# A change to a kernel

A Trainium2 kernel in raw Bass. Each change is traced through the code before it is run; then its result is given, and at the end why.

## The kernel

This version passes the check below. Parts that the changes do not touch are left out, as marked.

~~~python
from contextlib import ExitStack
import concourse.bass as bass
from concourse import mybir
ALU = mybir.AluOpType
ACT = mybir.ActivationFunctionType
AX = mybir.AxisListType
F32 = mybir.dt.float32
F16 = mybir.dt.float16
U32 = mybir.dt.uint32
P = 128
HEADS = 16
DH = 64
# ... lines 13 to 16 left out
WF_BITS = 13
FLOOR = 1e-15
def flamingo_layer(nc, x, ctx_in, g_xattn, g_ffn, wq, wk, wv, wo, bo, ffn_w, ffn_b, logits, u, out):
    B, SQ, D = x.shape
    _, J, CD = ctx_in.shape
    ID = HEADS * DH
    HJ = HEADS * J
    NOPS = ffn_w.shape[0]
    KT = D // P
    CT = CD // P
    HP = ID // P
    BJ = B * J
    NQ = SQ // P
    NC = -(-HJ // P)
    PW = 2 * J
    BODY = (NC - 1) * P
    TAIL = HJ - BODY
    TH = TAIL // 2
    LOW = NC * P
# ... lines 36 to 39 left out
    BANKS = [(h, min(h + HB, HEADS)) for h in range(0, HEADS, HB)]
# ... lines 41 to 43 left out
    assert B == 4 and D == 512 and len(BANKS) == 3
    with ExitStack() as stack:
        def sb(name, shape, dt=F32):
            return stack.enter_context(nc.sbuf_tensor(name, shape, dt))
        def sem(name):
            return stack.enter_context(nc.semaphore(name))
        class Carve:
            def __init__(self, base):
                self.base, self.at = base, 0
# ... lines 53 to 70 stand in the diff
        assert c.at <= 3 * SLOT_WORDS
# ... lines 72 to 90 stand in the diff
        wqT = c.take(HP * D).rearrange("p (h n) -> p h n", h=HP)
# ... lines 92 to 107 stand in the diff
        cst = sb("cst", [P, 32])
        stats = sb("stats", [P, 64])
        red = sb("red", [P, 64])
        VV, WO, KK, WQ, WF = range(5)
        FROM = [0, 5, 8, 13, 16]
        PARTS = [4, 2, 4, 2, 1]
        amax, top, pow2, rcp = red[:, 20:25], red[:, 25:30], red[:, 30:35], red[:, 35:40]
        scale_v, scale_q, scale_f, back_o = red[:, 40:41], red[:, 41:42], red[:, 42:43], red[:, 43:44]
# ... lines 116 to 120 left out
        gates, gate_in = cst[:, 4:6], cst[:, 6:8]
        neg_half, eps = cst[:, 8:9], cst[:, 9:10]
        rsum = cst[:, 16:32]
        bn1, mv1, rstd1, ve1 = stats[:, 0:6], stats[:, 6:8], stats[:, 8:9], stats[:, 9:10]
        bn2, mv2, rstd2, ve2 = stats[:, 12:18], stats[:, 18:20], stats[:, 20:21], stats[:, 21:22]
        mx, sums = stats[:, 24:40], stats[:, 40:56]
# ... lines 127 to 134 stand in the diff
        ctxT_done, ctxT_copied = sem("ctxT_done"), sem("ctxT_copied")
        v_done, v_copied, v_scaled, v_scaled_end = sem("v_done"), sem("v_copied"), sem("v_scaled"), sem("v_scaled_end")
        k_done, k_copied = sem("k_done"), sem("k_copied")
        parts_ready, amax_ready, amax_spread, pow_step = (
            [sem(f"{w}{m}") for m in range(5)] for w in ("parts_ready", "amax_ready", "amax_spread", "pow_step"))
        scale_v_ready, scale_q_ready, scale_f_ready = sem("scale_v_ready"), sem("scale_q_ready"), sem("scale_f_ready")
        wqT_done, wqT_even, wqT_odd = sem("wqT_done"), sem("wqT_even"), sem("wqT_odd")
        wf_scaled, wf_hi, wf_lo = sem("wf_scaled"), sem("wf_hi"), sem("wf_lo")
        a_done, a_hi, a_lo = sem("a_done"), sem("a_hi"), sem("a_lo")
        vwT_done, vwT_hi, vwT_tail, vwT_lo = sem("vwT_done"), sem("vwT_hi"), sem("vwT_tail"), sem("vwT_lo")
        v_staged, v_stage_hi, v_stage_lo = sem("v_staged"), sem("v_stage_hi"), sem("v_stage_lo")
        k_staged, k_stage_hi, k_stage_lo = sem("k_staged"), sem("k_stage_hi"), sem("k_stage_lo")
        vw_turned = [sem(f"vw_turned{t}") for t in range(KT)]
# ... lines 148 to 154 stand in the diff
            sem("x_stats"), sem("x_var"), sem("ve1_ready"), sem("x_rstd"), sem("xn_ready"), sem("res_ready"))
        x_hi, x_lo, xT_turned = sem("x_hi"), sem("x_lo"), sem("xT_turned")
        s_done, mx_ready, shifted, exp_done = sem("s_done"), sem("mx_ready"), sem("shifted"), sem("exp_done")
        sum_ready, rsum_ready, p_ready, p_hi, p_lo, pT_turned, pad_zeroed = (
            sem("sum_ready"), sem("rsum_ready"), sem("p_ready"), sem("p_hi"), sem("p_lo"), sem("pT_turned"), sem("pad_zeroed"))
        p_tail, pT_parts = sem("p_tail"), [sem(f"pT_part{i}") for i in range(3)]
        o_done, x2_ready, x2_stats, x2_var, ve2_ready, x2_rstd, x2n_ready, x2b_ready = (
            sem("o_done"), sem("x2_ready"), sem("x2_stats"), sem("x2_var"), sem("ve2_ready"), sem("x2_rstd"), sem("x2n_ready"), sem("x2b_ready"))
        x2_hi, x2_lo, x2T_turned, f_done, out_ready = (
            sem("x2_hi"), sem("x2_lo"), sem("x2T_turned"), sem("f_done"), sem("out_ready"))
# ... lines 165 to 167 left out
        def valid(q):
            return not isinstance(q, int) or 0 <= q < NQ
        def nth(q, b, per=1):
            return q * (B * per) + b * per
        def positive(q, b, back):
            return not isinstance(q, int) or q * B + b - back >= 0
        def is_last(q, b):
            return isinstance(q, int) and q * B + b == NT - 1
        def is_first(q, b):
            return isinstance(q, int) and (q, b) == (0, 0)
# ... lines 178 to 189 left out
        def steps(eng, step):
            for n in range(FIRST):
                step(*tile(0, 0, n))
            with eng.Fori(FIRST // B, FIRST // B + LOOPS) as q:
                for n in range(B):
                    step(*tile(q, FIRST % B, n))
            for n in range(FIRST + LOOPS * B, NT + 3):
                step(*tile(0, 0, n))
        UNITS = KT * HP
        V_BANKS = [0, 4, 2]
        A_BANKS = [6, 2, 0, 4]
# ... lines 201 to 206 stand in the diff
            return u % STAGED_EACH == STAGED_EACH - 1
        def staged_before(u):
            return u // STAGED_EACH
        def highs_after(u):
            return u + 1 - staged_before(u + 1)
        def lows_after(u):
            return highs_after(u) + (u + 1) // HP * (LOWS - 1)
        def pair_banks(first):
            return banks[:, first:first + 2, 0:BJ].rearrange("p e (b j) -> p e b j", b=B)
        def pair_of_stage(stage):
            return stage.rearrange("p e (b j) -> p e b j", b=B)
        def pair_of_heads(cols):
            return cols.rearrange("p b (e j) -> p e b j", e=2)
        def one_bank(first, e, start, stop):
            return banks[:, first + e, 0:BJ].rearrange("p (b j) -> p b j", b=B)[:, :, start:stop]
# ... lines 222 to 226 left out
        def _(sp):
# ... lines 228 to 230 left out
            for n in range(2):
                cols = slice(n * ID // 2, (n + 1) * ID // 2)
                sp.dma_start(wv_raw[:, :, cols], wv.rearrange("(k p) n -> p k n", p=P)[:, :, cols]).then_inc(wv_loaded[n], 16)
            for n in range(2):
                rows = slice(n * HP // 2, (n + 1) * HP // 2)
                sp.dma_start(wo_raw[:, rows, :], wo.rearrange("(h p) n -> p h n", p=P)[:, rows, :]).then_inc(wo_loaded[n], 16)
            for n in range(2):
                cols = slice(n * ID // 2, (n + 1) * ID // 2)
                sp.dma_start(wk_raw[:, :, cols], wk.rearrange("(k p) n -> p k n", p=P)[:, :, cols]).then_inc(wk_loaded[n], 16)
            sp.wait_ge(idx_ready, 1)
            op = sp.value_load(pick_idx[0:1, 0:1], min_val=0, max_val=NOPS - 1)
            sp.dma_start(wf_raw, ffn_w[bass.ds(op, 1), :, :].rearrange("o (k p) n -> p (o k) n", p=P)).then_inc(wf_loaded, 16)
# ... lines 243 to 248 stand in the diff
            def turn_x(q1, b1):
                due(x_lo, nth(q1, b1) + 1)
                if positive(q1, b1, 2):
                    due(s_done, nth(q1, b1, len(BANKS)) - len(BANKS))
# ... lines 253 to 283 stand in the diff
                q3, b3 = tile(q, b, -3)
                ql, bl = tile(q, b, 3)
                def store():
                    sp.wait_ge(out_ready, nth(q3, b3) + 1)
                    sp.dma_start(out[b3, bass.ds(q3 * P, P), :], outb[:, b3 % 2, :]).then_inc(out_stored[b3 % 2], 16)
                if valid(q3) and valid(q):
                    store()
                if valid(q2):
                    if positive(q2, b2, 1) and not is_last(q2, b2):
# ... lines 293 to 305 left out
                if valid(q):
# ... lines 307 to 312 left out
                    for piece in early:
                        for s, half_ready in enumerate((p_hi, p_lo)):
                            due(half_ready, pieces_done(q, b, piece))
                            sp.dma_start_transpose(turned[:, s * NC:s * NC + EARLY, :],
                                                   ps[:, s * LOW:s * LOW + EARLY * P]).then_inc(pT_parts[s], 16)
                    due(p_tail, nth(q, b) + 1)
                    if early:
                        sp.dma_start_transpose(turned[:, EARLY:NC, :], ps[:, EARLY * P:LOW]).then_inc(pT_parts[2], 16)
# ... lines 321 to 326 stand in the diff
        @block.gpsimd
        def _(pool):
            nc.gpsimd.memset(ident[:, :], 0.0).then_inc(ident_zero, 1)
            pool.wait_ge(ident_zero, 1)
            nc.gpsimd.affine_select(out=ident[:, :], in_=ident[:, :], compare_op=ALU.not_equal, fill=1.0, base=0,
                                    pattern=[[-1, P]], channel_multiplier=1).then_inc(ident_ready, 1)
            pool.dma_start(gate_in[:, 0:1], g_xattn.rearrange("(a n) -> a n", a=1).to_broadcast([P, 1])).then_inc(gates_loaded, 16)
            pool.dma_start(gate_in[:, 1:2], g_ffn.rearrange("(a n) -> a n", a=1).to_broadcast([P, 1])).then_inc(gates_loaded, 16)
# ... lines 335 to 338 left out
            def x_scale(q1, b1):
                pool.wait_ge(x_var, nth(q1, b1) + 1)
                nc.gpsimd.tensor_tensor(ve1, mv1[:, 1:2], eps, ALU.add).then_inc(ve1_ready, 1)
                pool.wait_ge(ve1_ready, nth(q1, b1) + 1)
                nc.gpsimd.tensor_tensor(rstd1, ve1, neg_half, ALU.pow).then_inc(x_rstd, 1)
# ... lines 344 to 412 stand in the diff
                    nc.gpsimd.tensor_tensor(res[:, b2, :], res[:, b2, :], bias[:, 1, :], ALU.add).then_inc(x2b_ready, 1)
            steps(pool, step)
        @block.scalar
        def _(act):
            for b in range(B):
                act.wait_ge(ctxT_done, b + 1)
                nc.scalar.copy(ctxT[:, :, b * J:(b + 1) * J],
                               banks[:, b, 0:CT * J].rearrange("p (k n) -> p k n", k=CT)).then_inc(ctxT_copied, 1)
            act.wait_ge(small_loaded, 32)
# ... lines 422 to 438 left out
            def copy_k(h):
                act.wait_ge(k_done, h + 2)
                nc.scalar.copy(kT[:, h:h + 2, :], banks[:, k_bank(h):k_bank(h) + 2, 0:BJ]).then_inc(k_copied, 1)
# ... lines 442 to 444 left out
            copy_k(0)
            def value_high(t, h):
                u = t * HP + h
                act.wait_ge(vwT_done, 2 * (u + 1))
                if staged(u):
                    n = staged_before(u)
                    if n >= 2:
# ... lines 452 to 482 stand in the diff
                        if n:
# ... lines 484 to 493 stand in the diff
                q1, b1 = tile(q, b, 1)
                q2, b2 = tile(q, b, -2)
                if valid(q2):
                    act.wait_ge(x2n_ready, nth(q2, b2) + 1)
                    if positive(q2, b2, 1):
                        act.wait_ge(x2T_turned, nth(q2, b2, 16))
                    nc.scalar.activation(x2s[:, 0, :], x2n, ACT.Copy, scale=2.0 ** XN_BITS).then_inc(x2_hi, 1)
                first = is_first(q, b)
                if valid(q):
                    exponentials(q, b, 0)
                if valid(q1) and not first:
                    x_high(q1, b1)
                if valid(q):
                    exponentials(q, b, 1)
                    exponentials(q, b, 2)
                    *_, last = pieces(q, b)
                    for piece in pieces(q, b):
                        probs_high(q, b, piece)
# ... lines 512 to 517 stand in the diff
                act.wait_ge(shifted, nth(q, b, NB) + k + 1)
                nc.scalar.activation(probs[:, cols], probs[:, cols], ACT.Exp, scale=exp_scale).then_inc(exp_done, 1)
            def probs_high(q, b, piece):
                h0, h1 = heads_of(piece)
                act.wait_ge(p_ready, pieces_done(q, b, piece))
                if piece[0] == 0 and positive(q, b, 1):
                    act.wait_ge(pT_turned, nth(q, b, 16))
                    if isinstance(q, int) and (q, b) == (0, 1):
# ... lines 526 to 533 left out
        def _(dve):
# ... lines 535 to 540 left out
            nc.vector.tensor_scalar(pick[0:1, 56:64], shifted_logits, pick[0:1, 33:34], None, ALU.subtract).then_inc(pick_step, 1)
            dve.wait_ge(pick_step, 7)
            nc.vector.tensor_tensor(pick[0:1, 64:72], pick[0:1, 56:64], pick[0:1, 48:56], ALU.subtract).then_inc(pick_step, 1)
# ... lines 544 to 546 left out
            nc.vector.max_index(pick_idx[0:1, :], pick[0:1, 72:80], pick[0:1, 64:72]).then_inc(idx_ready, 1)
            def part(m, n, data):
                return nc.vector.tensor_reduce(part_of(m, n), data, AX.XY, ALU.max, apply_absolute_value=True).then_inc(parts_ready[m], 1)
# ... lines 550 to 571 stand in the diff
            def value_part(n):
                dve.wait_ge(v_copied, n + 1)
                part(VV, n, vT[:, 2 * n:2 * n + 2, :])
            def key_part(n):
                dve.wait_ge(k_copied, n + 1)
                part(KK, n, kT[:, 2 * n:2 * n + 2, :])
# ... lines 578 to 591 left out
            nc.vector.scalar_tensor_tensor(out=scale_v, in0=rcp[:, VV:VV + 1], scalar=2.0 ** FOLD_BITS, in1=rcp[:, WO:WO + 1],
                                           op0=ALU.mult, op1=ALU.mult).then_inc(scale_v_ready, 1)
            dve.wait_ge(scale_v_ready, 1)
            for h0, h1 in ((0, 2), (2, 5)):
                nc.vector.tensor_scalar(vT[:, h0:h1, :], vT[:, h0:h1, :], scale_v, None, ALU.mult).then_inc(v_scaled, 1)
            def value_low(t, h):
                u = t * HP + h
                if staged(u):
                    return
                first = V_BANKS[u % 3]
# ... lines 602 to 633 stand in the diff
                        power_of_two(KK, 6)
                        power_of_two(WQ, 7)
                        dve.wait_ge(pow_step[KK], 3)
                        dve.wait_ge(pow_step[WQ], 3)
# ... lines 638 to 657 stand in the diff
                        dve.wait_ge(x_stats, 1)
                        x_variance()
                    if v == 4:
# ... lines 661 to 664 left out
                        x_moments(0, 1)
                    if v == 9:
                        dve.wait_ge(x_stats, 2)
# ... lines 668 to 674 stand in the diff
                                           in1=pow2[:, WQ:WQ + 1], op0=ALU.mult, op1=ALU.mult).then_inc(exp_scale_ready, 1)
            nc.vector.scalar_tensor_tensor(out=back_o, in0=pow2[:, VV:VV + 1], scalar=back * 2.0 ** -PROB_BITS,
                                           in1=pow2[:, WO:WO + 1], op0=ALU.mult, op1=ALU.mult).then_inc(o_scale_ready, 1)
            dve.wait_ge(gate_ready, 1)
            nc.vector.scalar_tensor_tensor(out=f_scale, in0=pow2[:, WF:WF + 1], scalar=2.0 ** (-WF_BITS - XN_BITS),
                                           in1=gates[:, 1:2], op0=ALU.mult, op1=ALU.mult).then_inc(f_scale_ready, 1)
            dve.wait_ge(o_scale_ready, 1)
            nc.vector.tensor_tensor(o_scale, back_o, gates[:, 0:1], ALU.mult).then_inc(o_scale_ready, 1)
# ... lines 683 to 685 left out
            def step(q, b):
                q1, b1 = tile(q, b, 1)
# ... lines 688 to 690 left out
                def maxima(k):
                    h0, h1 = BANKS[k]
                    dve.wait_ge(s_done, nth(q, b, NB) + k + 1)
                    nc.vector.reduce_max(mx[:, h0:h1], by_head(s_ps[b % 2][:, k, 0:(h1 - h0) * J]), AX.X).then_inc(mx_ready, 1)
                def shift(k):
                    h0, h1 = BANKS[k]
# ... lines 697 to 699 left out
                def softmax(piece):
                    h0, h1 = heads_of(piece)
# ... lines 702 to 710 left out
                def probs_low(piece):
                    h0, h1 = heads_of(piece)
# ... lines 713 to 783 left out
        def _(pe):
# ... lines 785 to 790 left out
            for b in range(B):
                for k in range(CT):
                    mm = nc.tensor.transpose(banks[:, b, k * J:(k + 1) * J], ctx_raw[:, b, k * P:(k + 1) * P], ident[0:J, 0:J])
                mm.then_inc(ctxT_done, 1)
            pe.wait_ge(ctxT_copied, B)
            for h in range(HP):
                if h % (HP // 2) == 0:
                    pe.wait_ge(wv_loaded[h // (HP // 2)], 16)
                for k in range(CT):
# ... lines 800 to 808 stand in the diff
                if h == 2:
                    pe.wait_ge(v_copied, HP // 2)
                if h >= 4 and h % 2 == 0:
                    pe.wait_ge(k_copied, h // 2)
                for k in range(CT):
                    mm = nc.tensor.matmul(banks[:, k_bank(h), 0:BJ], wk_raw[:, k, h * P:(h + 1) * P], ctxT[:, k, :],
                                          start=k == 0, stop=k == CT - 1)
                mm.then_inc(k_done, 1)
# ... lines 817 to 841 left out
            for t in range(KT):
                for h in range(HP):
# ... lines 844 to 846 left out
                    if u == 0:
                        pe.wait_ge(v_scaled, 1)
                        pe.wait_ge(pow_step[VV], 1)
                    if u == 1:
                        pe.wait_ge(pow_step[WO], 1)
                    if u == 2:
                        pe.wait_ge(v_scaled, 2)
                        pe.wait_ge(k_copied, 1)
# ... lines 855 to 875 stand in the diff
                        if h == 6:
                            pe.wait_ge(pow_step[WQ], 1)
                            query_turned(1)
# ... lines 879 to 887 stand in the diff
                    else:
                        key_bank_free(v - 4)
                    unit(A_BANKS[v % 4], wqT, kT, k, h, a_done)
            def keys_folded():
                pe.wait_ge(a_lo, highs_after(UNITS - 1))
                pe.wait_ge(k_stage_lo, staged_before(UNITS))
            def scores(q, b):
                pe.wait_ge(xT_turned, nth(q, b, 16) + 16)
                for n, (h0, h1) in enumerate(BANKS):
                    if positive(q, b, 2):
                        pe.wait_ge(shifted, nth(q, b, len(BANKS)) + n + 1 - 2 * len(BANKS))
                    else:
# ... lines 900 to 906 stand in the diff
                turned = probs_place(q, b)
                turns = 16 if not positive(q, b, 1) else 32
                if early:
# ... lines 910 to 913 left out
                if positive(q, b, 1):
# ... lines 915 to 968 left out
~~~

## The check

Each version is built for the chip and then run in the instruction-level simulator with its race detector on. The run must end, and the outputs must be finite and agree with the reference within bounds. A version can fail by a data race, a semaphore race, a deadlock, NaN or inf, wrong values, a read of memory that it has not written, or a refusal by the build. The simulator fills memory that was never written with NaN and refuses most reads of bytes that still belong to an earlier tile.

## Change 1, to the kernel above

~~~diff
--- before.py
+++ after.py
@@ -53,18 +53,35 @@
             def take(self, words):
                 self.at += words
                 return self.base[:, self.at - words:self.at]
-        A_WORDS = KT * B * HJ
+        A_WORDS = B * HJ
         SLOT_WORDS = B * KEYS // 2
-        fold_area = sb("fold_area", [P, KT * SLOT_WORDS])
-        a_split = fold_area[:, 0:A_WORDS].bitcast(F16).rearrange("p (k s b n) -> p k s b n", s=2, k=KT, b=B)
-        slots = fold_area[:, :].bitcast(F16).rearrange("p (t b n) -> p t b n", t=KT, b=B)
-        wf_raw = fold_area[:, (KT - 1) * SLOT_WORDS:(KT - 1) * SLOT_WORDS + KT * D].rearrange("p (k n) -> p k n", k=KT)
+        assert HP * D <= A_WORDS
+        fold_area = sb("fold_area", [P, (KT - 1) * SLOT_WORDS + A_WORDS])
+        def folded(k):
+            return fold_area[:, k * SLOT_WORDS:k * SLOT_WORDS + A_WORDS].bitcast(F16).rearrange("p (s b n) -> p s b n", s=2, b=B)
+        a_split = [folded(k) for k in range(KT)]
+        wo_raw = fold_area[:, (KT - 1) * SLOT_WORDS:(KT - 1) * SLOT_WORDS + HP * D].rearrange("p (h n) -> p h n", h=HP)
+        last_slot = sb("last_slot", [P, SLOT_WORDS])
+        c = Carve(last_slot)
+        res = c.take(4 * D).rearrange("p (r n) -> p r n", r=4)
+        outb = c.take(2 * D).rearrange("p (r n) -> p r n", r=2)
+        bias = c.take(2 * D).rearrange("p (k n) -> p k n", k=2)
+        x2T = c.take(D).bitcast(F16).rearrange("p (s k n) -> p s k n", s=2, k=KT)
+        x2n = c.take(D)
+        assert c.at <= SLOT_WORDS
+        wf_again = last_slot[:, 2 * D:6 * D].rearrange("p (k n) -> p k n", k=KT)
+        def slot(t):
+            words = last_slot[:, :] if t == KT - 1 else fold_area[:, t * SLOT_WORDS:(t + 1) * SLOT_WORDS]
+            return words.bitcast(F16).rearrange("p (b n) -> p b n", b=B)
+        slots = [slot(t) for t in range(KT)]
         vw_area = sb("vw_area", [P, KT * SLOT_WORDS])
         vw = vw_area[:, :].bitcast(F16).rearrange("p (t b c n) -> p t b c n", t=KT, b=B, n=P)
         c = Carve(vw_area)
         wv_raw = c.take(CT * ID).rearrange("p (k n) -> p k n", k=CT)
         ctx_raw = c.take(B * CD)[0:J, :].rearrange("p (b n) -> p b n", b=B)
         assert c.at <= SLOT_WORDS
+        c.at = SLOT_WORDS
+        wf_raw = c.take(KT * D).rearrange("p (k n) -> p k n", k=KT)
         c.at = 2 * SLOT_WORDS
         wk_raw = c.take(CT * ID).rearrange("p (k n) -> p k n", k=CT)
         ctxT = c.take(CT * BJ).rearrange("p (k n) -> p k n", k=CT)
@@ -72,19 +89,18 @@
         c.at = 3 * SLOT_WORDS
         wq_raw = c.take(KT * ID).rearrange("p (k n) -> p k n", k=KT)
         assert c.at <= 4 * SLOT_WORDS
-        early = sb("early", [P, HP * D + HP * BJ])
+        early = sb("early", [P, 8 * D])
         c = Carve(early)
-        wo_raw = c.take(HP * D).rearrange("p (h n) -> p h n", h=HP)
+        xs = c.take(D).bitcast(F16).rearrange("p (s n) -> p s n", s=2)
+        xin = c.take(4 * D).rearrange("p (r n) -> p r n", r=4)
+        xT = c.take(2 * D).bitcast(F16).rearrange("p (r s k n) -> p r s k n", r=2, s=2, k=KT)
+        xn = c.take(D)
+        c.at = 3 * D
         vT = c.take(HP * BJ).rearrange("p (h n) -> p h n", h=HP)
-        c = Carve(early)
-        xin = c.take(2 * D).rearrange("p (r n) -> p r n", r=2)
-        xn = c.take(D)
-        xs = c.take(D).bitcast(F16).rearrange("p (s n) -> p s n", s=2)
-        xT = c.take(2 * D).bitcast(F16).rearrange("p (r s k n) -> p r s k n", r=2, s=2, k=KT)
-        res = c.take(4 * D).rearrange("p (r n) -> p r n", r=4)
-        bias = c.take(2 * D).rearrange("p (k n) -> p k n", k=2)
-        assert c.at <= HP * D + HP * BJ
-        k_stage = res[:, 2:4, :].rearrange("p r n -> p (r n)")[:, 0:2 * BJ].rearrange("p (e n) -> p e n", e=2)
+        assert c.at <= 8 * D
+        c.at = 3 * D
+        k_stage = c.take(2 * BJ).rearrange("p (e n) -> p e n", e=2)
+        assert c.at <= 5 * D
         late = sb("late", [P, HP * D + HP * BJ])
         c = Carve(late)
         kT = c.take(HP * BJ).rearrange("p (h n) -> p h n", h=HP)
@@ -92,16 +108,13 @@
         c.at -= 4 * BJ
         v_stage = c.take(4 * BJ).rearrange("p (r e n) -> p r e n", r=2, e=2)
         c = Carve(late)
-        x2n = c.take(D)
         x2s = c.take(D).bitcast(F16).rearrange("p (s n) -> p s n", s=2)
-        x2T = c.take(D).bitcast(F16).rearrange("p (s k n) -> p s k n", s=2, k=KT)
-        outb = c.take(2 * D).rearrange("p (r n) -> p r n", r=2)
         probs = c.take(HJ)
         ps = c.take(KEYS // 2).bitcast(F16)
         pT = c.take(KEYS // 2).bitcast(F16).rearrange("p (c n) -> p c n", n=P)
+        wf_split = c.take(KT * D).bitcast(F16).rearrange("p (s k n) -> p s k n", s=2, k=KT)
         assert c.at <= HP * D + HP * BJ
         pT_last = fold_area[:, 0:KEYS // 2].bitcast(F16).rearrange("p (c n) -> p c n", n=P)
-        wf_split = sb("wf_split", [P, KT * D])[:, :].bitcast(F16).rearrange("p (s k n) -> p s k n", s=2, k=KT)
         ident = sb("ident", [P, P])
         pick_area = sb("pick_area", [P, 88])
         pick, pick_idx = pick_area[0:1, 0:80], pick_area[0:1, 80:88].bitcast(U32)
@@ -127,8 +140,8 @@
         banks = stack.enter_context(nc.psum_tensor("banks", [P, 8, 512], F32))
         s_ps = [banks[:, 0:3, :], banks[:, 5:8, :]]
         o_ps, f_ps = banks[:, 3, :], banks[:, 4, :]
-        ctx_loaded, wf_loaded, small_loaded, gates_loaded, bias_loaded = (
-            sem("ctx_loaded"), sem("wf_loaded"), sem("small_loaded"), sem("gates_loaded"), sem("bias_loaded"))
+        ctx_loaded, wf_loaded, small_loaded, gates_loaded, bias_loaded, wf_reloaded = (
+            sem("ctx_loaded"), sem("wf_loaded"), sem("small_loaded"), sem("gates_loaded"), sem("bias_loaded"), sem("wf_reloaded"))
         wv_loaded, wo_loaded, wq_loaded, wk_loaded = ([sem(f"{w}_loaded{n}") for n in range(2)] for w in ("wv", "wo", "wq", "wk"))
         ident_zero, ident_ready, floor_set, consts_set, pads_set = (
             sem("ident_zero"), sem("ident_ready"), sem("floor_set"), sem("consts_set"), sem("pads_set"))
@@ -148,7 +161,7 @@
         pick_step, idx_ready, gate_ready = sem("pick_step"), sem("idx_ready"), sem("gate_ready")
         exp_scale_ready, o_scale_ready, f_scale_ready, bias_ready = (
             sem("exp_scale_ready"), sem("o_scale_ready"), sem("f_scale_ready"), sem("bias_ready"))
-        x_loaded = [sem(f"x_loaded{r}") for r in range(2)]
+        x_loaded = [sem(f"x_loaded{r}") for r in range(B)]
         turn_due = sem("turn_due")
         out_stored = [sem(f"out_stored{r}") for r in range(2)]
         x_stats, x_var, ve1_ready, x_rstd, xn_ready, res_ready = (
@@ -201,6 +214,8 @@
         WQ_BANKS = [6, 7, 2, 3, 0, 1, 4, 5]
         LOWS = 4
         STAGED_EACH = 5
+        K_AFTER = [(1, 1), (1, 6), (2, 3)]
+        K_ORDER = [*range(KT - 2), KT - 1, KT - 2]
         def k_bank(h):
             return 2 + h if h < 2 else 6 + h % 2
         def staged(u):
@@ -243,6 +258,8 @@
             for n in range(2):
                 rows = slice(n * KT // 2, (n + 1) * KT // 2)
                 sp.dma_start(wq_raw[:, rows, :], wq.rearrange("(k p) n -> p k n", p=P)[:, rows, :]).then_inc(wq_loaded[n], 16)
+            for r in range(2):
+                sp.dma_start(xin[:, r, :], x[r, 0:P, :]).then_inc(x_loaded[r], 16)
             def due(semaphore, count):
                 sp.wait_ge(semaphore, count)
                 sp.sem_inc(turn_due, 1)
@@ -253,31 +270,40 @@
                 sp.dma_start_transpose(xT[:, b1 % 2].rearrange("p s k n -> p (s k) n"),
                                        xs.rearrange("p s n -> p (s n)")).then_inc(xT_turned, 16)
             def load_x(ql, bl):
-                sp.wait_ge(res_ready, nth(ql, bl) - 1)
-                sp.dma_start(xin[:, bl % 2, :], x[bl, bass.ds(ql * P, P), :]).then_inc(x_loaded[bl % 2], 16)
+                if positive(ql, bl, 4):
+                    sp.wait_ge(res_ready, nth(ql, bl) - 3)
+                else:
+                    sp.wait_ge(k_stage_lo, staged_before(UNITS))
+                sp.dma_start(xin[:, bl, :], x[bl, bass.ds(ql * P, P), :]).then_inc(x_loaded[bl], 16)
             def turn_values(t):
-                sp.wait_ge(pads_set, 1 if t < KT - 1 else 2)
+                sp.wait_ge(pads_set, KT)
                 sp.wait_ge(vwT_tail, t + 1)
                 sp.wait_ge(vwT_lo, lows_after((t + 1) * HP - 1))
                 sp.wait_ge(v_stage_lo, staged_before((t + 1) * HP))
                 if t == 0:
                     sp.wait_ge(v_done, HP)
                     sp.wait_ge(ctxT_done, B)
+                if t == 1:
+                    sp.wait_ge(parts_ready[WF], 1)
                 if t == 2:
                     sp.wait_ge(k_done, HP)
                 if t == 3:
                     sp.wait_ge(wqT_done, HP)
                     sp.wait_ge(parts_ready[WQ], 2)
                 for b in range(B):
-                    sp.dma_start_transpose(vw[:, t, b, :, :], slots[:, t, b, :]).then_inc(vw_turned[t], 16)
-            for t in range(KT - 1):
-                turn_values(t)
+                    sp.dma_start_transpose(vw[:, t, b, :, :], slots[t][:, b, :]).then_inc(vw_turned[t], 16)
+            turn_values(0)
+            turn_values(1)
             sp.wait_ge(vwT_done, 2 * UNITS)
-            sp.dma_start(bias[:, 0, :], bo.rearrange("(a n) -> a n", a=1).to_broadcast([P, D])).then_inc(bias_loaded, 16)
-            sp.dma_start(bias[:, 1, :], ffn_b[bass.ds(op, 1), :].to_broadcast([P, D])).then_inc(bias_loaded, 16)
-            turn_values(KT - 1)
             turn_x(0, 0)
+            turn_values(2)
             turn_x(0, 1)
+            turn_values(3)
+            def load_late():
+                sp.wait_ge(vw_turned[KT - 1], 16 * B)
+                sp.dma_start(bias[:, 0, :], bo.rearrange("(a n) -> a n", a=1).to_broadcast([P, D])).then_inc(bias_loaded, 16)
+                sp.dma_start(bias[:, 1, :], ffn_b[bass.ds(op, 1), :].to_broadcast([P, D])).then_inc(bias_loaded, 16)
+                sp.dma_start(wf_again, ffn_w[bass.ds(op, 1), :, :].rearrange("o (k p) n -> p (o k) n", p=P)).then_inc(wf_reloaded, 16)
             def step(q, b):
                 q1, b1 = tile(q, b, 1)
                 q2, b2 = tile(q, b, -2)
@@ -321,6 +347,8 @@
                     due(p_lo, pieces_done(q, b, last))
                     start = NC + EARLY if early else 0
                     sp.dma_start_transpose(turned[:, start:, :], ps[:, start * P:]).then_inc(pT_turned, 16)
+                if is_first(q, b):
+                    load_late()
             steps(sp, step)
             for r in range(2):
                 sp.wait_ge(out_stored[r], 16 * (NT // 2))
@@ -344,69 +372,76 @@
             def residual(q1, b1):
                 if positive(q1, b1, 4):
                     pool.wait_ge(out_ready, nth(q1, b1) - 3)
-                nc.gpsimd.tensor_tensor(res[:, b1, :], xin[:, b1 % 2, :], bias[:, 0, :], ALU.add).then_inc(res_ready, 1)
-            def pads(first, end):
-                return slots[:, first:end].rearrange("p t b (s n) -> p (t b s) n", s=2)[:, :, BODY + TAIL + TH:LOW]
-            nc.gpsimd.memset(pads(0, KT - 1), 0.0).then_inc(pads_set, 1)
-            wf_flat = wf_raw.rearrange("p k n -> p (k n)")
+                nc.gpsimd.tensor_tensor(res[:, b1, :], xin[:, b1, :], bias[:, 0, :], ALU.add).then_inc(res_ready, 1)
+            for t in range(KT):
+                nc.gpsimd.memset(slots[t].rearrange("p b (s n) -> p (b s) n", s=2)[:, :, BODY + TAIL + TH:LOW], 0.0).then_inc(pads_set, 1)
             def staged_value(n):
                 t, h = divmod((n + 1) * STAGED_EACH - 1, HP)
                 value = pair_of_stage(v_stage[:, n % 2, :, :])
-                hi, lo = (pair_of_heads(slots[:, t, :, at + h * PW:at + (h + 1) * PW]) for at in (0, LOW))
+                hi, lo = (pair_of_heads(slots[t][:, :, at + h * PW:at + (h + 1) * PW]) for at in (0, LOW))
                 pool.wait_ge(v_staged, n + 1)
                 nc.gpsimd.tensor_copy(hi, value).then_inc(v_stage_hi, 1)
                 pool.wait_ge(v_stage_hi, n + 1)
                 nc.gpsimd.tensor_tensor(lo, value, hi, ALU.subtract).then_inc(v_stage_lo, 1)
             def staged_key(n):
-                k, h = divmod((n + 1) * STAGED_EACH - 1, HP)
+                turn, h = divmod((n + 1) * STAGED_EACH - 1, HP)
+                k = K_ORDER[turn]
                 value = pair_of_stage(k_stage)
-                hi, lo = (pair_of_heads(a_split[:, k, s, :, h * PW:(h + 1) * PW]) for s in range(2))
-                pool.wait_ge(vw_turned[k], 16 * B)
+                hi, lo = (pair_of_heads(a_split[k][:, s, :, h * PW:(h + 1) * PW]) for s in range(2))
+                if k < KT - 1:
+                    pool.wait_ge(vw_turned[k], 16 * B)
                 pool.wait_ge(k_staged, n + 1)
                 nc.gpsimd.tensor_copy(hi, value).then_inc(k_stage_hi, 1)
                 pool.wait_ge(k_stage_hi, n + 1)
                 nc.gpsimd.tensor_tensor(lo, value, hi, ALU.subtract).then_inc(k_stage_lo, 1)
-            staged_value(0)
-            pool.wait_ge(scale_f_ready, 1)
-            nc.gpsimd.tensor_tensor(wf_flat, wf_flat, scale_f.to_broadcast([P, KT * D]), ALU.mult).then_inc(wf_scaled, 1)
-            staged_value(1)
-            pool.wait_ge(wf_scaled, 1)
-            pool.wait_ge(wf_hi, 1)
-            nc.gpsimd.tensor_tensor(wf_split[:, 1, :, :].rearrange("p k n -> p (k n)"), wf_flat,
-                                    wf_split[:, 0, :, :].rearrange("p k n -> p (k n)"), ALU.subtract).then_inc(wf_lo, 1)
-            pool.wait_ge(wf_lo, 1)
-            nc.gpsimd.memset(pads(KT - 1, KT), 0.0).then_inc(pads_set, 1)
-            for n in range(2, staged_before(UNITS)):
+            for n in range(staged_before(UNITS)):
                 staged_value(n)
             staged_key(0)
             x_scale(0, 0)
             staged_key(1)
+            staged_key(2)
             x_scale(0, 1)
-            staged_key(2)
-            pool.wait_ge(bias_loaded, 32)
-            pool.wait_ge(gate_ready, 1)
-            for k in range(2):
-                nc.gpsimd.tensor_tensor(bias[:, k, :], bias[:, k, :], gates[:, k:k + 1].to_broadcast([P, D]), ALU.mult).then_inc(bias_ready, 1)
-            pool.wait_ge(bias_ready, 2)
-            staged_key(3)
-            pool.wait_ge(x_loaded[0], 16)
-            residual(0, 0)
-            pool.wait_ge(x_loaded[1], 16)
-            for n in range(4, staged_before(UNITS)):
+            for n in range(3, staged_before(UNITS)):
                 staged_key(n)
             pool.wait_ge(a_done, 2 * UNITS)
             nc.gpsimd.memset(ps.rearrange("p (s n) -> p s n", s=2)[:, :, BODY + TAIL + TH:LOW], 0.0).then_inc(pad_zeroed, 1)
+            wf_flat = wf_again.rearrange("p k n -> p (k n)")
+            def biases():
+                pool.wait_ge(bias_loaded, 32)
+                pool.wait_ge(gate_ready, 1)
+                for k in range(2):
+                    nc.gpsimd.tensor_tensor(bias[:, k, :], bias[:, k, :], gates[:, k:k + 1].to_broadcast([P, D]), ALU.mult).then_inc(bias_ready, 1)
+                pool.wait_ge(bias_ready, 2)
+            def weights_scaled():
+                pool.wait_ge(wf_reloaded, 16)
+                pool.wait_ge(scale_f_ready, 1)
+                nc.gpsimd.tensor_tensor(wf_flat, wf_flat, scale_f.to_broadcast([P, KT * D]), ALU.mult).then_inc(wf_scaled, 1)
+            def weights_low():
+                pool.wait_ge(wf_scaled, 1)
+                pool.wait_ge(wf_hi, 1)
+                nc.gpsimd.tensor_tensor(wf_split[:, 1, :, :].rearrange("p k n -> p (k n)"), wf_flat,
+                                        wf_split[:, 0, :, :].rearrange("p k n -> p (k n)"), ALU.subtract).then_inc(wf_lo, 1)
+                pool.wait_ge(wf_lo, 1)
             def step(q, b):
                 q1, b1 = tile(q, b, 1)
                 q2, b2 = tile(q, b, -2)
+                first, second, third = (isinstance(q, int) and q * B + b == n for n in range(3))
                 if valid(q2):
                     pool.wait_ge(x2_var, nth(q2, b2) + 1)
                     nc.gpsimd.tensor_tensor(ve2, mv2[:, 1:2], eps, ALU.add).then_inc(ve2_ready, 1)
                     pool.wait_ge(ve2_ready, nth(q2, b2) + 1)
                     nc.gpsimd.tensor_tensor(rstd2, ve2, neg_half, ALU.pow).then_inc(x2_rstd, 1)
-                if valid(q1):
-                    if not isinstance(q, int) or nth(q1, b1) > 1:
-                        x_scale(q1, b1)
+                if valid(q1) and not first:
+                    x_scale(q1, b1)
+                if second:
+                    biases()
+                    residual(0, 0)
+                    residual(0, 1)
+                    weights_scaled()
+                if third:
+                    weights_low()
+                    residual(0, 2)
+                if valid(q1) and not first and not second:
                     residual(q1, b1)
                 if valid(q2):
                     pool.wait_ge(x2n_ready, nth(q2, b2) + 1)
@@ -452,31 +487,25 @@
                         act.wait_ge(v_stage_lo, n - 1)
                     nc.scalar.copy(v_stage[:, n % 2, :, :], banks[:, V_BANKS[u % 3]:V_BANKS[u % 3] + 2, 0:BJ]).then_inc(v_staged, 1)
                 else:
-                    nc.scalar.copy(pair_of_heads(slots[:, t, :, h * PW:(h + 1) * PW]), pair_banks(V_BANKS[u % 3])).then_inc(vwT_hi, 1)
+                    nc.scalar.copy(pair_of_heads(slots[t][:, :, h * PW:(h + 1) * PW]), pair_banks(V_BANKS[u % 3])).then_inc(vwT_hi, 1)
             for t in range(KT):
-                if t == KT - 1:
-                    act.wait_ge(wf_lo, 1)
                 for h in range(HP):
                     value_high(t, h)
-                    if t < KT - 1 and h == 3:
-                        copy_k(2 * t + 2)
-                    if (t, h) == (1, 4):
-                        act.wait_ge(wf_scaled, 1)
-                        nc.scalar.copy(wf_split[:, 0, :, :], wf_raw).then_inc(wf_hi, 1)
+                    if (t, h) in K_AFTER:
+                        copy_k(2 * K_AFTER.index((t, h)) + 2)
                 act.wait_ge(vwT_hi, highs_after((t + 1) * HP - 1))
-                nc.scalar.copy(slots[:, t, :, LOW + BODY:LOW + BODY + TAIL], slots[:, t, :, BODY:HJ]).then_inc(vwT_tail, 1)
-            for r in range(2):
-                act.dma_start(xin[:, r, :], x[r, 0:P, :]).then_inc(x_loaded[r], 16)
+                nc.scalar.copy(slots[t][:, :, LOW + BODY:LOW + BODY + TAIL], slots[t][:, :, BODY:HJ]).then_inc(vwT_tail, 1)
             act.wait_ge(scale_q_ready, 1)
             for h in range(0, HP, 2):
                 act.wait_ge(wqT_done, h + 1)
                 if h == 6:
                     act.wait_ge(v_stage_lo, staged_before(UNITS))
                 nc.scalar.activation(wqT[:, h, :], banks[:, WQ_BANKS[h], :], ACT.Copy, scale=scale_q).then_inc(wqT_even, 1)
-            for k in range(KT):
-                act.wait_ge(vw_turned[k], 16 * B)
+            for turn, k in enumerate(K_ORDER):
+                if k < KT - 1:
+                    act.wait_ge(vw_turned[k], 16 * B)
                 for h in range(HP):
-                    v = k * HP + h
+                    v = turn * HP + h
                     act.wait_ge(a_done, 2 * (v + 1))
                     if staged(v):
                         n = staged_before(v)
@@ -484,10 +513,10 @@
                             act.wait_ge(k_stage_lo, n)
                         nc.scalar.copy(k_stage, banks[:, A_BANKS[v % 4]:A_BANKS[v % 4] + 2, 0:BJ]).then_inc(k_staged, 1)
                     else:
-                        nc.scalar.copy(pair_of_heads(a_split[:, k, 0, :, h * PW:(h + 1) * PW]), pair_banks(A_BANKS[v % 4])).then_inc(a_hi, 1)
+                        nc.scalar.copy(pair_of_heads(a_split[k][:, 0, :, h * PW:(h + 1) * PW]), pair_banks(A_BANKS[v % 4])).then_inc(a_hi, 1)
                     if v == 5:
                         x_high(0, 0)
-                    if v == 22:
+                    if v == 14:
                         x_high(0, 1)
             act.wait_ge(exp_scale_ready, 1)
             def step(q, b):
@@ -512,6 +541,9 @@
                     act.wait_ge(p_hi, pieces_done(q, b, last))
                     nc.scalar.copy(ps.rearrange("p (s n) -> p s n", s=2)[:, :, HJ:HJ + TH],
                                    ps[:, BODY:HJ].rearrange("p (s n) -> p s n", s=2)).then_inc(p_tail, 1)
+                if isinstance(q, int) and (q, b) == (0, 1):
+                    act.wait_ge(wf_scaled, 1)
+                    nc.scalar.copy(wf_split[:, 0, :, :], wf_again).then_inc(wf_hi, 1)
             NB = len(BANKS)
             def exponentials(q, b, k):
                 cols = slice(BANKS[k][0] * J, BANKS[k][1] * J)
@@ -550,22 +582,22 @@
             def largest(m):
                 dve.wait_ge(parts_ready[m], PARTS[m])
                 nc.vector.reduce_max(amax[:, m:m + 1], parts_of(m), AX.X).then_inc(amax_ready[m], 1)
-            def power_of_two(m, bank):
+            def power_of_two(m, bank, at=0):
                 dve.wait_ge(amax_spread[m], 1)
-                nc.vector.reduce_max(top[:, m:m + 1], banks[:, bank, 0:P], AX.X).then_inc(pow_step[m], 1)
+                nc.vector.reduce_max(top[:, m:m + 1], banks[:, bank, at:at + P], AX.X).then_inc(pow_step[m], 1)
                 dve.wait_ge(pow_step[m], 1)
                 nc.vector.tensor_scalar(pow2[:, m:m + 1].bitcast(U32), top[:, m:m + 1].bitcast(U32), 0x7F800000, None,
                                         ALU.bitwise_and).then_inc(pow_step[m], 1)
                 dve.wait_ge(pow_step[m], 2)
                 nc.vector.reciprocal(rcp[:, m:m + 1], pow2[:, m:m + 1]).then_inc(pow_step[m], 1)
             def x_moments(q1, b1):
-                dve.wait_ge(x_loaded[b1 % 2], (q1 * 2 + b1 // 2 + 1) * 16)
-                nc.vector.bn_stats(bn1, xin[:, b1 % 2, :]).then_inc(x_stats, 1)
+                dve.wait_ge(x_loaded[b1], nth(q1, 0, 4) * 4 + 16)
+                nc.vector.bn_stats(bn1, xin[:, b1, :]).then_inc(x_stats, 1)
             def x_variance():
                 nc.vector.bn_aggr(mv1, bn1).then_inc(x_var, 1)
             def x_normalized(q1, b1):
                 dve.wait_ge(x_rstd, nth(q1, b1) + 1)
-                nc.vector.tensor_scalar(xn, xin[:, b1 % 2, :], mv1[:, 0:1], rstd1, ALU.subtract, ALU.mult).then_inc(xn_ready, 1)
+                nc.vector.tensor_scalar(xn, xin[:, b1, :], mv1[:, 0:1], rstd1, ALU.subtract, ALU.mult).then_inc(xn_ready, 1)
             def x_low(q1, b1):
                 dve.wait_ge(x_hi, nth(q1, b1) + 1)
                 low(xs[:, 1, :], xn, 2.0 ** XN_BITS, xs[:, 0, :]).then_inc(x_lo, 1)
@@ -602,32 +634,28 @@
                 dve.wait_ge(vwT_hi, highs_after(u))
                 if h < HP - 1:
                     cols = slice(h * PW, (h + 1) * PW)
-                    nc.vector.tensor_tensor(pair_of_heads(slots[:, t, :, LOW + h * PW:LOW + (h + 1) * PW]), pair_banks(first),
-                                            pair_of_heads(slots[:, t, :, cols]), ALU.subtract).then_inc(vwT_lo, 1)
+                    nc.vector.tensor_tensor(pair_of_heads(slots[t][:, :, LOW + h * PW:LOW + (h + 1) * PW]), pair_banks(first),
+                                            pair_of_heads(slots[t][:, :, cols]), ALU.subtract).then_inc(vwT_lo, 1)
                 else:
                     for e, start, stop, beyond in LAST_LOWS:
                         key = (HEADS - 2 + e) * J
-                        nc.vector.tensor_tensor(slots[:, t, :, key + beyond + start:key + beyond + stop], one_bank(first, e, start, stop),
-                                                slots[:, t, :, key + start:key + stop], ALU.subtract).then_inc(vwT_lo, 1)
+                        nc.vector.tensor_tensor(slots[t][:, :, key + beyond + start:key + beyond + stop], one_bank(first, e, start, stop),
+                                                slots[t][:, :, key + start:key + stop], ALU.subtract).then_inc(vwT_lo, 1)
             for t in range(KT):
                 for h in range(HP):
                     value_low(t, h)
-                    if (t, h) == (0, 2):
+                    if (t, h) == K_AFTER[0]:
                         dve.wait_ge(wf_loaded, 16)
                         part(WF, 0, wf_raw)
                         largest(WF)
-                    if (t, h) == (0, 3):
                         key_part(0)
-                    if (t, h) == (0, 6):
-                        power_of_two(WF, 7)
-                        dve.wait_ge(pow_step[WF], 3)
-                        nc.vector.tensor_scalar(scale_f, rcp[:, WF:WF + 1], 2.0 ** WF_BITS, None, ALU.mult).then_inc(scale_f_ready, 1)
-                    if 0 < t < KT - 1 and h == 3:
-                        dve.wait_ge(wq_loaded[t - 1], 16)
-                        part(WQ, t - 1, wq_raw[:, (t - 1) * KT // 2:t * KT // 2, :])
-                    if t < KT - 1 and h == 6:
-                        key_part(t + 1)
-                    if (t, h) == (2, 6):
+                    if (t, h) in K_AFTER[1:]:
+                        n = K_AFTER.index((t, h)) - 1
+                        dve.wait_ge(wq_loaded[n], 16)
+                        part(WQ, n, wq_raw[:, n * KT // 2:(n + 1) * KT // 2, :])
+                        key_part(n + 1)
+                    if (t, h) == (KT - 2, HP - 1):
+                        key_part(HP // 2 - 1)
                         largest(WQ)
                         largest(KK)
                     if (t, h) == (KT - 1, 3):
@@ -638,20 +666,24 @@
                         nc.vector.scalar_tensor_tensor(out=scale_q, in0=rcp[:, KK:KK + 1], scalar=2.0 ** FOLD_BITS, in1=rcp[:, WQ:WQ + 1],
                                                        op0=ALU.mult, op1=ALU.mult).then_inc(scale_q_ready, 1)
                         dve.wait_ge(scale_q_ready, 1)
+                        power_of_two(WF, 6, P)
+                        dve.wait_ge(pow_step[WF], 3)
+                        nc.vector.tensor_scalar(scale_f, rcp[:, WF:WF + 1], 2.0 ** WF_BITS, None, ALU.mult).then_inc(scale_f_ready, 1)
             for h in range(1, HP, 2):
                 dve.wait_ge(wqT_done, h + 1)
                 if h == 5:
                     dve.wait_ge(v_stage_lo, staged_before(UNITS))
                 nc.vector.tensor_scalar(wqT[:, h, :], banks[:, WQ_BANKS[h], :], scale_q, None, ALU.mult).then_inc(wqT_odd, 1)
-            for k in range(KT):
-                dve.wait_ge(vw_turned[k], 16 * B)
+            for turn, k in enumerate(K_ORDER):
+                if k < KT - 1:
+                    dve.wait_ge(vw_turned[k], 16 * B)
                 for h in range(HP):
-                    v = k * HP + h
+                    v = turn * HP + h
                     cols = slice(h * PW, (h + 1) * PW)
                     if not staged(v):
                         dve.wait_ge(a_hi, highs_after(v))
-                        nc.vector.tensor_tensor(pair_of_heads(a_split[:, k, 1, :, cols]), pair_banks(A_BANKS[v % 4]),
-                                                pair_of_heads(a_split[:, k, 0, :, cols]), ALU.subtract).then_inc(a_lo, 1)
+                        nc.vector.tensor_tensor(pair_of_heads(a_split[k][:, 1, :, cols]), pair_banks(A_BANKS[v % 4]),
+                                                pair_of_heads(a_split[k][:, 0, :, cols]), ALU.subtract).then_inc(a_lo, 1)
                     if v == 1:
                         x_moments(0, 0)
                     if v == 2:
@@ -668,7 +700,7 @@
                         x_variance()
                     if v == 12:
                         x_normalized(0, 1)
-                    if v == 24:
+                    if v == 16:
                         x_low(0, 1)
             back = 2.0 ** -FOLD_BITS
             nc.vector.scalar_tensor_tensor(out=exp_scale, in0=pow2[:, KK:KK + 1], scalar=back * 2.0 ** -XN_BITS * DH ** -0.5,
@@ -800,9 +832,9 @@
                     mm = nc.tensor.matmul(banks[:, h, 0:BJ], wv_raw[:, k, h * P:(h + 1) * P], ctxT[:, k, :],
                                           start=k == 0, stop=k == CT - 1)
                 mm.then_inc(v_done, 1)
-            def spread(m, bank):
+            def spread(m, bank, at=0):
                 pe.wait_ge(amax_ready[m], 1)
-                nc.tensor.transpose(banks[:, bank, 0:P], amax[:, m:m + 1].to_broadcast([P, P]), ident[:, :]).then_inc(amax_spread[m], 1)
+                nc.tensor.transpose(banks[:, bank, at:at + P], amax[:, m:m + 1].to_broadcast([P, P]), ident[:, :]).then_inc(amax_spread[m], 1)
             def keys_of(h):
                 if h % (HP // 2) == 0:
                     pe.wait_ge(wk_loaded[h // (HP // 2)], 16)
@@ -855,21 +887,19 @@
                     if u == 5:
                         pe.wait_ge(v_scaled_end, 1)
                     unit(V_BANKS[u % 3], wo_raw, vT, t, h, vwT_done)
-                    if t < KT - 1 and h == 3:
-                        for hk in (2 + 2 * t, 3 + 2 * t):
-                            keys_of(hk)
-                    if (t, h) == (0, 5):
-                        pe.wait_ge(k_copied, 2)
-                        spread(WF, 7)
-                    if (t, h) == (1, 0):
-                        pe.wait_ge(pow_step[WF], 1)
+                    if (t, h) in K_AFTER:
+                        hk = 2 * K_AFTER.index((t, h)) + 2
+                        keys_of(hk)
+                        keys_of(hk + 1)
                     if t == KT - 1:
                         if h == 3:
                             pe.wait_ge(k_copied, HP // 2)
+                            spread(WF, 6, P)
                             spread(KK, 6)
                             spread(WQ, 7)
                         if h == 5:
                             pe.wait_ge(pow_step[KK], 1)
+                            pe.wait_ge(pow_step[WF], 1)
                             for n in range(2):
                                 pe.wait_ge(wq_loaded[n], 16)
                             query_turned(0)
@@ -879,9 +909,9 @@
             for h in range(2, HP):
                 value_bank_free(UNITS - 4 + h // 2)
                 query_turned(h)
-            for k in range(KT):
+            for turn, k in enumerate(K_ORDER):
                 for h in range(HP):
-                    v = k * HP + h
+                    v = turn * HP + h
                     if v < 4:
                         pe.wait_ge(wqT_even, v + 1)
                         pe.wait_ge(wqT_odd, v + 1)
@@ -900,7 +930,7 @@
                         keys_folded()
                     for k in range(KT):
                         mm = split_products(s_ps[b % 2][:, n, 0:(h1 - h0) * J], lambda s: xT[:, b % 2, s, k, :],
-                                            lambda s: a_split[:, k, s, b, h0 * J:h1 * J], k == 0, k == KT - 1)
+                                            lambda s: a_split[k][:, s, b, h0 * J:h1 * J], k == 0, k == KT - 1)
                     mm.then_inc(s_done, 1)
             def attention(q, b):
                 *early, last = pieces(q, b)
~~~

### Trace

1. The diff in order.
 - Carving: `fold_area` becomes (KT-1) slots plus A_WORDS, and `a_split` a list. `wo_raw` moves to its last part. `last_slot` is new and holds `res`, `outb`, `bias`, `x2T`, `x2n`. `wf_again` is words 2D:6D of it. `wf_raw` moves into `vw_area`. `early` shrinks to 8D. `wf_split` moves into `late`.
 - Semaphores: `wf_reloaded` is added; `x_loaded` grows from 2 to B entries.
 - `K_AFTER` and `K_ORDER` are added.
 - SP: loads x rows 0 and 1, has new waits in `load_x`, reorders the turns, adds `load_late`.
 - Pool: pads per slot; biases, weight scaling and first residuals move into steps 0 to 2.
 - ACT, DVE, PE: new indexing and order; `spread(WF, 6, P)`; a new `x_moments` wait.

2. `early`. `xs` is 0:D, `xin` D:5D, `xT` 5D:7D, `xn` 7D:8D, sum 8D. `vT` starts at 3D and `k_stage` is 3D:5D, over `xin` rows 2 and 3. Can `load_x` land on live `k_stage`? Rows 2 and 3 of the first block take the branch `sp.wait_ge(k_stage_lo, staged_before(UNITS))`, which is after the last staged key. Rows 0 and 1 lie at D:3D, below `vT`. `turn_x(0, 0)` follows `sp.wait_ge(vwT_done, 2 * UNITS)`, so `vT` is dead before `xT` is written. These close.

3. `last_slot`. The carve is 4D+2D+2D+D+D = 10D = 5120 words, against SLOT_WORDS = B * KEYS // 2. The line giving KEYS is left out; with KEYS equal to 2*LOW as the halves of `ps` suggest, SLOT_WORDS is NC*512, and the assert holds for NC of at least 10. J is not printed, so the assert and the total space cannot be settled from the printed lines. A refusal stays possible.

4. `wo_raw` against `a_split[3]`. The `K_ORDER` list is [0, 1, 3, 2], so `a_split[3]` is filled in turn 2. ACT waits for `a_done`, which PE raises after the value units that read `wo_raw`; the DVE's `largest` work on WO is earlier than its scaled V. For the other three, `if k < KT - 1` keeps the wait on `vw_turned[k]`. Ordered.

5. `wf_again` lies over `res` rows 2, 3 and `outb`. SP loads it after `vw_turned[3]` reaches 64. Pool scales it in step 1, ACT writes the high half after `wf_scaled`, and `weights_low` in step 2 ends with `pool.wait_ge(wf_lo, 1)` before `residual(0, 2)`. `res` is therefore safe. The old ACT wait on `wf_lo` is removed; whether PE has its own wait before the feed-forward product is in lines left out, so that question stays open.

6. PSUM bank 6 takes two transposes, at columns 0:128 and 128:256. PE waits for `pow_step[KK]` and `pow_step[WF]` before `query_turned(0)` reuses the bank. The DVE reads KK at columns 0:128 while PE might still be issuing? PE issues `spread(WF, 6, P)` first and KK second, and the Trainium skill's TensorE page states that matmuls complete in program order, so KK's semaphore also covers WF's write. Closed.

7. `x_loaded`. Each row r now has its own semaphore. The increments: SP's startup loop gives `x_loaded[0]` and `x_loaded[1]` 16 each; `load_x(ql, bl)` gives `x_loaded[bl]` 16 per call. With `xin[:, bl, :]` and one load per tile, row r receives 16 per value of q: 16 after q = 0, 32 after q = 1, 48 after q = 2.

8. The wait is `dve.wait_ge(x_loaded[b1], nth(q1, 0, 4) * 4 + 16)`. The helper is `return q * (B * per) + b * per`, and the assert fixes B == 4. With per = 4, `nth(q1, 0, 4)` is q1 * 16. Multiplied by 4 it is q1 * 64.
 - q1 = 0: 0 + 16 = 16. Met by the first load.
 - q1 = 1: 64 + 16 = 80. The row has 32 after its second load.
 - q1 = 2: 144, against 48.
 The old form `(q1 * 2 + b1 // 2 + 1) * 16` counted two loads of a row per q, which agrees with two buffers and four tiles; the new form counts four loads per q on a row that gets one.

9. Can further loads raise row 0 to 80 while the DVE waits? That needs five loads, up to tile (4, 0). `load_x(2, 0)` first waits `res_ready >= nth(2, 0) - 3` = 5, the residual of tile (1, 0). Pool issues that residual after `x_scale(1, 0)`, which waits on `x_var` for tile (1, 0). That comes from `x_variance`, after `x_moments(1, 0)`, the very instruction behind the wait. So row 0 stops at 32, the DVE waits for 80, Pool waits for the DVE, and SP waits for Pool. The cycle is closed.

10. Is tile (1, 0) ever reached? It is when NQ = SQ // P is at least 2. SQ is not printed, but `steps` runs a `Fori` over q with tiles addressed at run time, and `turn_x`, `nth` and `positive` all serve several q. The first four tiles run with 16 met; the fifth stops. No other increment of `x_loaded` stands in the printed lines, and the old ACT loads were removed.

11. Weighing. The wait for 80 on a semaphore that can reach only 32 is certain on every schedule once the second block of queries starts. A refusal over `last_slot` depends on an unseen J, and a race on `wf_split` depends on an unseen PE wait. The forecast is that the run does not end: DVE, Pool and SP wait on one another at tile (1, 0).

Verdict before the run: it deadlocks (chance of passing: 4 in 100).

### Result

The version deadlocked.

~~~text
DeadlockException: Deadlock detected!
simulate(): machine quiescent with 19 timeline(s) still parked — deadlock:
  core 0 I-1120: parked on SemWait { wait: SyncWait { sync_type: semaphore, id: 217, ant_name: Some("x2n_ready"), wait_mode: sem_ge_imm, wait_value: Some(2), wait_reg: None }, receive_overhead_ns: 4 }
  core 0 I-1766: parked on SemWait { wait: SyncWait { sync_type: semaphore, id: 180, ant_name: Some("x_loaded0"), wait_mode: sem_ge_imm, wait_value: Some(80), wait_reg: None }, receive_overhead_ns: 7 }
  core 0 I-186: parked on SemWait { wait: SyncWait { sync_type: semaphore, id: 220, ant_name: Some("x2_lo"), wait_mode: sem_ge_imm, wait_value: Some(2), wait_reg: None }, receive_overhead_ns: 0 }
  core 0 I-3045: parked on SemWait { wait: SyncWait { sync_type: semaphore, id: 221, ant_name: Some("x2T_turned"), wait_mode: sem_ge_imm, wait_value: Some(32), wait_reg: None }, receive_overhead_ns: 12 }
  core 0 I-674: parked on SemWait { wait: SyncWait { sync_type: semaphore, id: 214, ant_name: Some("x2_var"), wait_mode: sem_ge_imm, wait_value: Some(2), wait_reg: None }, receive_overhead_ns: 35 }
[cut]
~~~

## Trying a fix

Steps 7 and 8 found it: I-1766 is parked on x_loaded0 for 80, the count that `x_moments` asks at q1 = 1, where the row has 32. The message is cut. The repair must ask 16 per block; no other printed wait multiplies twice.

~~~diff
--- before.py
+++ after.py
@@ -592,5 +592,5 @@
                 nc.vector.reciprocal(rcp[:, m:m + 1], pow2[:, m:m + 1]).then_inc(pow_step[m], 1)
             def x_moments(q1, b1):
-                dve.wait_ge(x_loaded[b1], nth(q1, 0, 4) * 4 + 16)
+                dve.wait_ge(x_loaded[b1], nth(q1, 0, 4) + 16)
                 nc.vector.bn_stats(bn1, xin[:, b1, :]).then_inc(x_stats, 1)
             def x_variance():
~~~

With B at 4, `nth(q1, 0, 4) + 16` is 16, 32, 48 for successive blocks, exactly what one load per row and block supplies. The next load of a row waits for a residual that follows this wait, so the count cannot run ahead. No space changes. The remaining risk is a second fault that the early stop hid, such as an ordering of `wf_split` or `outb` resting on left-out lines; a pass is the likelier outcome. Chance of passing: 85 in 100.

The patched version passed the check.

The run confirms the cure: with the wait at 16 per block the check passes, and no second fault showed behind the deadlock (the patched version was not run on a chip). The patch adds no order and gives up no part of the change; no other printed wait needs mending. The concern over `wf_split` and `outb` rested on left-out lines; the run reported no race there. The calls of `load_x` are in left-out lines too, so the one load per row and block is inferred from `ql, bl = tile(q, b, 3)`; the message and the pass fit it.

## Why change 1 failed

A wait for at least a count must be reachable by increments that are not themselves behind that wait. Here a row's later load depends on work after its `x_moments`. Before the change the multiplier matched two loads of a row per block. A chip would hang too (not run); the Trainium skill's page on debugging hangs lists unsatisfiable semaphore waits as a cause.

The trace in hindsight. Steps 7 and 8 decided it, with the part of step 9 that puts the third load behind the residual of tile (1, 0).

Step 1 says that Pool's work moves into "steps 0 to 2"; the code puts it in steps 1 and 2 (`second` and `third`), and step 0 only skips.

Step 2: "`k_stage` is 3D:5D" is false; the code takes 2 * BJ words from 3D, and the assert only bounds the end at 5D. The assert on `vT` holds 8 * BJ to 5D, so `k_stage` ends by 4.25D, still over rows of `xin` that the wait guards.

Step 9's "SP waits for Pool" is not shown: a waiter is parked on `x2_lo` 2, likely SP's, and that count fits tile (0, 1) in step (0, 3), before any third load of row 0. Step 11 repeats the claim. Pool likewise meets its `x2_var` wait before `x_scale`.

Steps 3, 5 and 10 rested on left-out lines. The deadlock settles 10. The patched version keeps the layout of 3 and the `wf_split` order of 5, and its check found no refusal or race there; that settles nothing about a chip.

To carry over. When a change splits a semaphore per buffer row, recount the increments one row gets per loop trip and evaluate each wait for the second trip, since the first trip can hide a wrong multiplier.
